# A change to a kernel

A Trainium2 kernel in raw Bass. Each change is traced through the code before it is run; then its result is given, and at the end why.

## The inputs

From the reference program:

~~~python
kernel_name = 'mk_xattn_ffn_d1_seqx_r8_d8a6bd'
~~~

The reference program's inputs, by name, type and shape:

~~~text
x: float32 [4, 512, 128]
ctx_1024: float32 [4, 154, 128]
mask_SxS2_ik0: int32 [512, 154]
L0_xattn_Wq: float32 [128, 128]
L0_xattn_bq: float32 [128]
L0_xattn_Wk: float32 [128, 128]
L0_xattn_bk: float32 [128]
L0_xattn_Wv: float32 [128, 128]
L0_xattn_bv: float32 [128]
L0_xattn_Wo: float32 [128, 128]
L0_xattn_bo: float32 [128]
L0_ffn_Wg: float32 [128, 16]
L0_ffn_W1: float32 [16, 128, 256]
L0_ffn_b1: float32 [16, 256]
L0_ffn_W11: float32 [16, 128, 256]
L0_ffn_b11: float32 [16, 256]
L0_ffn_W2: float32 [16, 256, 128]
L0_ffn_b2: float32 [16, 128]
L0_ffn_Ws1: float32 [128, 512]
L0_ffn_bs1: float32 [512]
L0_ffn_Ws11: float32 [128, 512]
L0_ffn_bs11: float32 [512]
L0_ffn_Ws2: float32 [512, 128]
L0_ffn_bs2: float32 [128]
~~~

## The kernel

This version passes the check below. Parts that the changes do not touch are left out, as marked.

~~~python
from contextlib import ExitStack
import concourse.bass as bass
from concourse import mybir
ALU = mybir.AluOpType
ACT = mybir.ActivationFunctionType
AX = mybir.AxisListType
F32 = mybir.dt.float32
F32R = mybir.dt.float32r
BF16 = mybir.dt.bfloat16
I32 = mybir.dt.int32
U32 = mybir.dt.uint32
P = 128
B, S, D = 4, 512, 128
NH, DK = 16, 8
SK = 154
SKP = 160
NG, HG = 4, 4
NE, H = 16, 256
NX = 18
NT = B * S // P
QT = S // P
TOK = B * S
EPS = 1e-5
MASKED = -float(2 ** 100)
BIG = 1e30
TILES = 2 * TOK // P + NE
SLOTS = TILES * P
RUN = TILES - 1
GROUPS = (0, 4, 5, 1, 6, 7, 2, 8, 9, 3, 10, 11)
FILL = 8
XW = D + 2
C_ID = 0
C_MQ = 128
C_MK = 129
C_SELM = 130
C_SELO = 134
C_EPS = 138
C_DESC = 139
C_UP = 155
C_T128 = 283
C_TILE = C_T128 + NE
C_SPARE = C_TILE + TILES
C_DEST = C_SPARE + TILES
C_QUAD = C_DEST + 2 * NT
C_ROW = C_QUAD + HG
C_FIRST = C_ROW + 1
C_LAST = C_FIRST + 1
C_END = C_LAST + 32
V_BQ, V_BK, V_B1, V_B11 = 0, 4, 8, 12
V_END = 16
CW = SKP + P
WE = 2 * H + 2 * D
WB = 2 * H + 4
WU = WB + D
RP = 5
RW = 8
RH = 3
RF = 8
class Chain:
    def __init__(self, eng, sem):
        self.eng, self.sem, self.base, self.i, self.per, self.k = eng, sem, 0, 0, 0, 0
    def then(self, ins):
        self.k += 1
        ins.then_inc(self.sem, 1)
        self.eng.wait_ge(self.sem, self.i * self.per + (self.base + self.k))
    def enter(self, i, per, first):
        self.base, self.i, self.per, self.k = self.base + self.k - first * per, i, per, 0
    def leave(self, end):
        assert self.k == self.per, (self.k, self.per)
        self.base, self.i, self.per, self.k = self.base + end * self.per, 0, 0, 0
def reach(eng, sem, i, per, k):
    if isinstance(i, int) and i * per + k <= 0:
        return
    eng.wait_ge(sem, i * per + k)
def first_of(i):
    return isinstance(i, int) and i == 0
def block_of(n):
    return 4 * GROUPS[n // 4] + n % 4
def rung(n):
    return sum(block_of(i) >= NE for i in range(n))
def build(nc, x, ctx_t, wq, wk, wv, wo, mask_q, mask_k, bias_cols, bv_rows, bo_rows, bs_rows, wg,
          w_shared, w_up, w_down, consts, out):
    stack = ExitStack()
    with stack:
        def sb(name, shape, dt=F32):
            return stack.enter_context(nc.sbuf_tensor(name, shape, dt))
        def sem(name):
            return stack.enter_context(nc.semaphore(name))
        slot_dram = nc.dram_tensor("slot_rows", (SLOTS, XW), F32, kind="Internal").ap()
        result_dram = nc.dram_tensor("result_rows", (SLOTS + 2 * TOK, D), F32, kind="Internal").ap()
        w_dram = nc.dram_tensor("w_biased", (NE, P, WU), F32, kind="Internal").ap()
        cst = sb("cst", [P, C_END])
        vec = sb("vec", [P, V_END])
        xs = sb("xs", [P, NT, D])
        x_hi, x_lo = sb("x_hi", [P, TOK], F32R), sb("x_lo", [P, TOK], F32R)
        bn, mv = sb("bn", [P, NT, 6]), sb("mv", [P, NT, 2])
        std, rstd, nmr = sb("std", [P, NT]), sb("rstd", [P, NT]), sb("nmr", [P, NT])
        xr = [sb(f"xr{k}", [P, NT, XW]) for k in range(2)]
        lg, top, one1, one2, scr2 = (sb(n, [P, NT, NE]) for n in ("lg", "top", "one1", "one2", "scr2"))
        m1, m2, mi, g1, g2, ex = (sb(n, [P, NT]) for n in ("m1", "m2", "mi", "g1", "g2", "ex"))
        sel = sb("sel", [P, NT, NE], BF16)
        cum, nb, thr = (sb(n, [P, B + 1, NE]) for n in ("cum", "nb", "thr"))
        end, delta, q_new, q_jump = (sb(n, [P, B, NE]) for n in ("end", "delta", "q_new", "q_jump"))
        q_last, q_step = sb("q_last", [P, B + 1, NE]), sb("q_step", [P, NE])
        rank, piece = sb("rank", [P, QT, NE]), sb("piece", [P, QT, NE])
        scr, past = sb("scr", [P, NE, NE]), sb("past", [P, B, NE])
        te_part, te_one, te_col = sb("te_part", [P, B]), sb("te_one", [P, B + 1]), sb("te_col", [P, 1])
        slot_f, slot = sb("slot_f", [P, 2, NT]), sb("slot", [P, 2, NT], U32)
        on_t = sb("on_t", [P, S])
        xn_b = on_t[:, :].rearrange("p (q d) -> p q d", q=QT)
        zero = sb("zero", [P, FILL * XW])
        table_in = sb("table_in", [P, 1])
        bsr = sb("bsr", [P, D])
        wg_s, wg_hl = sb("wg_s", [P, NE]), sb("wg_hl", [P, 2 * NE], F32R)
        w_raw = sb("w_raw", [P, 2, WE])
        up_b, one_b = sb("up_b", [P, P], BF16), sb("one_b", [P, P], BF16)
        w = sb("w", [P, 2, 2, 2 * H], F32R)
        wd = sb("wd", [P, NE, 2 * D])
        wr = sb("wr", [P, NE, WU])
        y_b = sb("y_b", [P, 2, D])
        attention = ExitStack()
        def sa(name, shape, dt=F32):
            return attention.enter_context(nc.sbuf_tensor(name, shape, dt))
        bor, row_nan = sa("bor", [P, D]), sa("row_nan", [P, QT])
        row_any, row_inv = sa("row_any", [P, QT]), sa("row_inv", [P, QT])
        wo_s, bvr, ctx_s = sa("wo_s", [P, D]), sa("bvr", [P, D]), sa("ctx_s", [P, B, CW])
        identb = sa("identb", [P, P], BF16)
        mq_b, mk_b = sa("mq_b", [P, QT, SK], BF16), sa("mk_b", [P, S], BF16)
        wq_hi, wq_lo = sa("wq_hi", [P, NG * P], F32R), sa("wq_lo", [P, NG * P], F32R)
        wk_hi, wk_lo = sa("wk_hi", [P, NG * P], F32R), sa("wk_lo", [P, NG * P], F32R)
        wv_hi, wv_lo = sa("wv_hi", [P, D], F32R), sa("wv_lo", [P, D], F32R)
        mbq, mbk = sa("mbq", [P, NG]), sa("mbk", [P, NG])
        mpad = sa("mpad", [P, 2, QT, P])
        vx, vl = sa("vx", [P, NH, 32]), sa("vl", [P, NG, HG, 32])
        c_hi, c_lo = sa("c_hi", [P, CW], F32R), sa("c_lo", [P, CW], F32R)
        k_part, k_stack = sa("k_part", [P, 2, SKP], F32R), sa("k_stack", [P, 2, SKP])
        ks, ksl = sa("ks", [P, NH, SKP], F32R), sa("ksl", [P, NG, HG, 32], F32R)
        v_all = sa("v_all", [P, 2, D])
        q_part, qs = sa("q_part", [P, 2, S], F32R), sa("qs", [P, NG, S], F32R)
        setup = ExitStack()
        def ss(name, shape, dt=F32):
            return setup.enter_context(nc.sbuf_tensor(name, shape, dt))
        wq_raw, wk_raw, wv_raw = ss("wq_raw", [P, NG * P]), ss("wk_raw", [P, NG * P]), ss("wv_raw", [P, D])
        mq_raw, mk_raw = ss("mq_raw", [P, QT, SK], I32), ss("mk_raw", [P, S], I32)
        setup.close()
        pf = sa("pf", [P, RP, S])
        o_s = sa("o_s", [P, S])
        rinv = sa("rinv", [P, QT, HG])
        on = sa("on", [P, QT, D])
        attention.close()
        te = sb("te", [1, TILES], I32)
        xg = sb("xg", [P, 2, 4, XW])
        wu = sb("wu", [P, RW, WU])
        x_t = sb("x_t", [P, 2, 4 * P])
        gate, dest = sb("gate", [P, TILES]), sb("dest", [P, TILES], U32)
        e_s, e_h = sb("e_s", [P, 2, H]), sb("e_h", [P, RH, H])
        yo = sb("yo", [P, 4, D])
        xo = sb("xo", [P, NT, 2, D])
        f_s, f_h = sb("f_s", [P, 2, S]), sb("f_h", [P, RF, S])
        ps = stack.enter_context(nc.psum_tensor("ps", [P, 8, 512], F32))
        Q_, M_, KS_, ST_, O_, T_ = 0, 1, 2, 4, 6, 7
        AB_, SUM_ = 2, (0, 6)
        TX_, A_, B_, Y_ = 0, 2, 4, 6
        (ld_x, ld_c, ld_w, ld_m, ld_ctx, ld_b, zeroed, dve_step, cleared, scanned, consts_done, whi_done, ln_var, ln_std, ln_step, normed, turned_mm, turned_hi, turned_lo, lgt_mm,
         xn_done, xt_done, xhi_done, xlo_done, ctx_hi_done, ctx_split, k_mm,
         k_part_done, k_stack_done, ks_done, ksl_done, v_mm, v_done, rinv_done, vx_done, vl_done, q_mm,
         q_part_done, qs_done, smax_mm, max_done, mt_mm, qmax_done, st_mm, exp_done, pv_mm, os_done, ot_mm,
         on_done, ont_mm, ont_done, x1_mm, x1_done, w_split, lg_done, ex_in, ex_done, copied, sel_done,
         rank_mm, rank_read, slots_done, sent, tile_known, te_summed, te_mm, a_mm, b_mm, silu_done, h_done, w2_mm,
         x2_done, tx_mm, xgt_done, meta_done, gate_mm, lin_mm, esilu_done, eh_done,
         ey_mm, yo_done, out_done, stored, ld_wk, ld_wq, ld_xr, ld_cr, ld_wr, pool_cleared, bias_done, wlo_done, scaled, wk_split, biased, w_kept, y_summed, ld_d) = (sem(n) for n in (
            "ld_x ld_c ld_w ld_m ld_ctx ld_b zeroed dve_step cleared scanned "
            "consts_done whi_done ln_var ln_std ln_step normed turned_mm turned_hi turned_lo lgt_mm "
            "xn_done xt_done xhi_done xlo_done ctx_hi_done ctx_split k_mm k_part_done "
            "k_stack_done ks_done ksl_done v_mm v_done rinv_done vx_done vl_done q_mm q_part_done qs_done smax_mm "
            "max_done mt_mm qmax_done st_mm exp_done pv_mm os_done ot_mm on_done ont_mm ont_done x1_mm x1_done "
            "w_split lg_done ex_in ex_done copied sel_done rank_mm rank_read slots_done sent tile_known te_summed te_mm a_mm b_mm "
            "silu_done h_done w2_mm x2_done tx_mm xgt_done meta_done "
            "gate_mm lin_mm esilu_done eh_done ey_mm yo_done out_done stored ld_wk ld_wq ld_xr ld_cr ld_wr pool_cleared bias_done wlo_done scaled wk_split biased w_kept y_summed ld_d").split())
        ld_f = [sem(f"ld_f{par}") for par in range(2)]
        ld_g = [sem(f"ld_g{par}") for par in range(2)]
        ld_u = [sem(f"ld_u{r}") for r in range(RW)]
        ld_r = [sem(f"ld_r{c}") for c in range(B)]
        returned = [sem(f"returned{r}") for r in range(4)]
        ident = cst[:, C_ID:C_ID + P]
        def up_weights(n):
            e = block_of(n)
            return wr[:, e, :] if e < NE else wu[:, rung(n) % RW, :]
        block = stack.enter_context(nc.Block())
        @block.sync
        def _(sp):
            sp.dma_start(xs[:, 0:QT, :], x[:, 0:QT, :]).then_inc(ld_x, 16)
            sp.dma_start(cst[:, :], consts).then_inc(ld_c, 16)
            sp.dma_start(wk_raw[:, :], wk).then_inc(ld_wk, 16)
            sp.dma_start(wq_raw[:, :], wq).then_inc(ld_wq, 16)
            sp.dma_start(vec[:, :], bias_cols).then_inc(ld_c, 16)
            sp.dma_start(ctx_s[:, 0:1, :], ctx_t[:, 0:1, :]).then_inc(ld_ctx, 16)
            sp.dma_start(mq_raw[:, :, :], mask_q).then_inc(ld_m, 16)
            sp.dma_start(mk_raw[:, :], mask_k).then_inc(ld_m, 16)
            for dst, src in ((wv_raw, wv), (bvr, bv_rows), (wg_s, wg)):
                sp.dma_start(dst[:, :], src).then_inc(ld_w, 16)
            sp.dma_start(xs[:, QT:NT, :], x[:, QT:NT, :]).then_inc(ld_xr, 16)
            sp.dma_start(ctx_s[:, 1:B, :], ctx_t[:, 1:B, :]).then_inc(ld_cr, 16)
            for dst, src in ((bor, bo_rows), (wo_s, wo)):
                sp.dma_start(dst[:, :], src).then_inc(ld_wr, 16)
            for e in range(2):
                sp.dma_start(w_raw[:, e, :], w_shared[e, :, :]).then_inc(ld_f[e], 16)
            sp.dma_start(bsr[:, :], bs_rows).then_inc(ld_b, 16)
            sp.dma_start(wd[:, :, :], w_down.rearrange("e p n -> p e n")).then_inc(ld_d, 16)
            sp.dma_start(wr[:, :, :], w_up.rearrange("e p n -> p e n")).then_inc(ld_d, 16)
            sp.wait_ge(pool_cleared, 1)
            sp.dma_start(slot_dram.rearrange("(p a s) n -> p a (s n)", p=P, s=FILL),
                         zero[:, :].unsqueeze(1).to_broadcast([P, TILES // FILL, FILL * XW])).then_inc(zeroed, 16)
            rows = slot_dram.rearrange("(g j p) n -> g p j n", p=P, j=4)
            def load_rows(g):
                if g >= 2:
                    sp.wait_ge(tx_mm, g - 1)
                    sp.wait_ge(meta_done, g - 1)
                sp.dma_start(xg[:, g % 2, :, :], rows[GROUPS[g]]).then_inc(ld_g[g % 2], 16)
            ring = [n for n in range(RUN) if block_of(n) >= NE]
            def load_weights(d):
                n = block_of(ring[d])
                e = sp.value_load(te[0:1, n:n + 1], min_val=0, max_val=NE - 1)
                if d >= RW:
                    sp.wait_ge(yo_done, ring[d - RW] + 1)
                sp.dma_start(wu[:, d % RW, :], w_dram[bass.ds(e, 1), :, :].rearrange("a p n -> (a p) n")
                             ).then_inc(ld_u[d % RW], 16)
# ... lines 228 to 236 left out
            d = RW
            for n in range(RUN):
                if n % 4 == 1 and n // 4 + 3 < TILES // 4:
                    load_rows(n // 4 + 3)
# ... lines 241 to 243 left out
            for r in range(4):
                sp.wait_ge(returned[r], (RUN - r + 3) // 4 * 16)
            pairs = result_dram[SLOTS:SLOTS + 2 * TOK, :].rearrange("(p t k) d -> p t k d", t=NT, k=2)
            for c in range(B):
# ... lines 248 to 254 left out
        def _(dve):
            chain = Chain(dve, dve_step)
            link = chain.then
            def statistics(tiles, rows):
                for t, row in zip(tiles, rows):
                    last = dve.bn_stats(bn[:, t, :], row)
                return last
            def block_statistics(c):
                tiles = range(QT * c, QT * c + QT)
                link(statistics(tiles, (xs[:, t, :] for t in tiles)))
                for t in tiles:
                    last = dve.bn_aggr(mv[:, t, :], bn[:, t, :])
                return last
            def scales(count, cols):
                dve.wait_ge(ln_std, count)
                link(dve.reciprocal(rstd[:, cols], std[:, cols]))
                dve.scalar_tensor_tensor(out=nmr[:, cols], in0=mv[:, cols, 0], scalar=-1.0, in1=rstd[:, cols],
                                         op0=ALU.mult, op1=ALU.mult).then_inc(scaled, 1)
            def norm_block(c):
                for t in range(QT):
                    last = dve.tensor_scalar(xn_b[:, t, :], xs[:, t, :], rstd[:, t:t + 1], nmr[:, t:t + 1],
                                             ALU.mult, ALU.add)
                last.then_inc(xn_done, 1)
            def batch_rows(b, nb, q):
                return xs[:, bass.ds((b + nb) * QT + q, 1), :].rearrange("p a d -> p (a d)")
            def batch_statistics(b, nb):
                reach(dve, x1_done, b, 1, nb + 1)
                statistics(range(QT), (batch_rows(b, nb, q) for q in range(QT))).then_inc(ln_step, 1)
                reach(dve, ln_step, b, 3, 3 * nb + 1)
                for q in range(QT):
                    last = dve.bn_aggr(mv[:, q, :], bn[:, q, :])
                last.then_inc(ln_var, 1)
# ... lines 287 to 299 left out
            def batch_low(b, nb):
                reach(dve, turned_hi, b, 1, nb + 1)
                tok = bass.ds((b + nb) * S, S)
                dve.tensor_tensor(x_lo[:, tok], ps[:, T_, :], x_hi[:, tok].bitcast(F32), ALU.subtract).then_inc(turned_lo, 1)
            def four(v, b):
                return v[:, QT * b:QT * b + QT]
            def four_rows(v, b):
                return four(v, b).unsqueeze(2).to_broadcast([P, QT, NE])
            desc = cst[:, C_DESC:C_DESC + NE].unsqueeze(1).to_broadcast([P, QT, NE])
            def largest(b, of, m, one):
                tiles = slice(QT * b, QT * b + QT)
                link(dve.tensor_reduce(four(m, b), of[:, tiles, :], AX.X, ALU.max))
                link(dve.tensor_tensor(one[:, tiles, :], of[:, tiles, :], four_rows(m, b), ALU.is_equal))
            def first_of_largest(b, one):
                tiles = slice(QT * b, QT * b + QT)
                link(dve.tensor_tensor(one[:, tiles, :], one[:, tiles, :], desc, ALU.mult))
                link(dve.tensor_reduce(four(mi, b), one[:, tiles, :], AX.X, ALU.max))
                link(dve.tensor_tensor(one[:, tiles, :], four_rows(mi, b), desc, ALU.is_equal))
            def read_logits(b):
                tiles = slice(QT * b, QT * b + QT)
                dve.wait_ge(lgt_mm, b + 1)
                parts = ps[:, M_, 0:2 * QT * NE].rearrange("p (t a e) -> p t a e", a=2, e=NE)
                link(dve.tensor_copy(lg[:, tiles, :], parts[:, :, 0, :]))
                dve.tensor_tensor(lg[:, tiles, :], parts[:, :, 1, :], lg[:, tiles, :], ALU.add).then_inc(lg_done, 1)
# ... lines 324 to 339 left out
            def gates(b):
                dve.wait_ge(ex_done, b + 1)
                link(dve.tensor_scalar(four(g2, b), four(ex, b), 1.0, None, ALU.add))
                link(dve.reciprocal(four(g1, b), four(g2, b)))
                tiles = slice(QT * b, QT * b + QT)
                dve.tensor_copy(xr[0][:, tiles, D:D + 1], four(g1, b).unsqueeze(2))
                dve.tensor_tensor(xr[1][:, tiles, D:D + 1], four(g1, b).unsqueeze(2), four(ex, b).unsqueeze(2), ALU.mult)
            def per_row(v):
                return v.unsqueeze(1).to_broadcast([P, QT, NE])
            def slots(b, step):
                tiles = slice(QT * b, QT * b + QT)
# ... lines 351 to 379 left out
            def next_blocks(b):
                dve.tensor_scalar(thr[:, b + 1, :], nb[:, b + 1, :], float(P), None, ALU.mult)
                link(dve.scalar_tensor_tensor(out=q_step[:, :], in0=delta[:, b, :], scalar=0.0, in1=q_jump[:, b, :],
                                              op0=ALU.is_gt, op1=ALU.mult))
                link(dve.tensor_tensor(q_last[:, b + 1, :], q_last[:, b, :], q_step[:, :], ALU.add))
            def tile_experts():
                link(dve.tensor_scalar(past[:, :, :], end[:, :, :], cst[:, C_ROW:C_ROW + 1], None, ALU.is_le))
                link(dve.tensor_reduce(te_part[:, :], past[:, :, :], AX.X, ALU.add))
                link(dve.scalar_tensor_tensor(out=te_one[:, 0:B], in0=past[:, :, NE - 1], scalar=-float(NE), in1=te_part[:, :],
                                              op0=ALU.mult, op1=ALU.add))
                dve.tensor_reduce(te_col[:, :], te_one[:, :], AX.X, ALU.add).then_inc(te_summed, 1)
            def low_block(c):
                dve.wait_ge(xhi_done, c + 1)
                dve.tensor_tensor(x_lo[:, c * S:(c + 1) * S], ps[:, T_, :],
                                  x_hi[:, c * S:(c + 1) * S].bitcast(F32), ALU.subtract).then_inc(xlo_done, 1)
            dve.memset(mpad[:, :, :, :], 0.0)
            for v, first in ((cum, 0), (nb, 1), (thr, P)):
                dve.memset(v[:, 0, :], float(first))
            dve.wait_ge(ld_x, 16)
            block_statistics(0).then_inc(ln_var, 1)
# ... lines 400 to 421 left out
            def other_lows():
                dve.wait_ge(whi_done, 4)
                for hi, lo, raw in ((wv_hi[:, :], wv_lo[:, :], wv_raw[:, :]),
                                    (wg_hl[:, 0:NE], wg_hl[:, NE:2 * NE], wg_s[:, :])):
                    last = dve.tensor_tensor(lo, raw, hi.bitcast(F32), ALU.subtract)
                last.then_inc(wlo_done, 1)
# ... lines 428 to 434 left out
            def empty_rows():
                link(dve.tensor_reduce(row_nan[:, :], mq_b[:, :, :], AX.X, ALU.max))
                link(dve.tensor_scalar(row_any[:, :], row_nan[:, :], 0.0, None, ALU.is_equal))
                link(dve.reciprocal(row_inv[:, :], row_any[:, :]))
                link(dve.tensor_tensor(row_nan[:, :], row_any[:, :], row_inv[:, :], ALU.mult))
                link(dve.tensor_scalar(row_nan[:, :], row_nan[:, :], -1.0, None, ALU.add))
            def add_bias(q):
                rows = xs[:, :, :].rearrange("p (b q) d -> p b q d", q=QT)[:, :, q, :]
                return dve.scalar_tensor_tensor(out=rows, in0=rows, scalar=row_nan[:, q:q + 1],
                                                in1=bor[:, :].unsqueeze(1).to_broadcast([P, B, D]),
                                                op0=ALU.add, op1=ALU.add)
            def key_stack(b, m):
                reach(dve, k_part_done, b, 4, m + 1)
                reach(dve, ks_done, b, 16, 4 * m - 4)
                dve.scalar_tensor_tensor(out=k_stack[:, m % 2, :], in0=ps[:, Q_, 0:SKP],
                                         scalar=vec[:, V_BK + m % 4:V_BK + m % 4 + 1], in1=k_part[:, m % 2, :].bitcast(F32),
                                         op0=ALU.add, op1=ALU.subtract).then_inc(k_stack_done, 1)
            def q_stack(b, m):
                reach(dve, q_part_done, b, 4, m + 1)
                reach(dve, st_mm, b, 20, 5 * m + 5 - 20)
                dve.scalar_tensor_tensor(out=qs[:, m % 4, :], in0=ps[:, Q_, :],
                                         scalar=vec[:, V_BQ + m % 4:V_BQ + m % 4 + 1], in1=q_part[:, m % 2, :].bitcast(F32),
                                         op0=ALU.add, op1=ALU.subtract).then_inc(qs_done, 1)
            def row_max(b, m, q):
                for a in range(2):
                    reach(dve, smax_mm, b, 32, 8 * m + 2 * q + a + 1)
                    dve.tensor_reduce(mpad[:, m % 2, q, 96 + 2 * a:98 + 2 * a],
                                      ps[:, KS_ + a, 0:2 * SK].rearrange("p (c k) -> p c k", c=2),
                                      AX.X, ALU.max, negate=True).then_inc(max_done, 1)
# ... lines 464 to 473 left out
            def value_rows(b, nb):
                reach(dve, v_mm, b, 1, nb + 1)
                reach(dve, vx_done, b, 4, 4 * nb)
                reach(dve, vl_done, b, 4, 4 * nb)
                dve.tensor_tensor(v_all[:, :, :], ps[:, M_, 0:2 * D].rearrange("p (a n) -> p a n", a=2),
                                  bvr[:, :].unsqueeze(1).to_broadcast([P, 2, D]), ALU.add).then_inc(v_done, 1)
            def add_attention(b, nb):
                reach(dve, x1_mm, b, 1, nb + 1)
                tiles = bass.ds((b + nb) * QT, QT)
                dve.tensor_tensor(xs[:, tiles, :], ps[:, T_, :].rearrange("p (q d) -> p q d", q=QT), xs[:, tiles, :],
                                  ALU.add).then_inc(x1_done, 1)
            def add_biases(i):
                rows = wr[:, 4 * i:4 * i + 4, WB:WB + D]
                dve.tensor_tensor(rows, rows, bsr[:, :].unsqueeze(1).to_broadcast([P, 4, D]), ALU.add).then_inc(biased, 1)
            def batch(b):
                last = b == B - 1
# ... lines 490 to 589 left out
            def add_shared(c):
                dve.wait_ge(w2_mm, 2 * c + 2)
                rows = xs[:, QT * c:QT * c + QT, :]
                dve.tensor_tensor(rows, ps[:, SUM_[c % 2], :].rearrange("p (q d) -> p q d", q=QT), rows,
                                  ALU.add).then_inc(x2_done, 1)
            def publish_tiles():
                dve.wait_ge(te_mm, 1)
                dve.tensor_copy(te[:, :], ps[0:1, M_, 0:TILES]).then_inc(tile_known, 1)
            last = B - 1
            gates(last - 1)
            slots(last - 1, 0)
            normalize(last, NG - 1)
            slots(last - 1, 1)
            linear_half(0)
            slots(last - 1, 2)
            slots(last - 1, 3)
            add_attention(last, 0)
            linear_half(1)
            batch_statistics(last, 0)
            linear_half(2)
            linear_half(3)
            batch_norm(last, 0)
            slots(last - 1, 4)
            linear_half(4)
            batch_low(last, 0)
            next_blocks(last - 1)
            linear_half(5)
            read_logits(last)
            for step in range(5):
                pick(last, step)
            linear_half(6)
            gates(last)
            linear_half(7)
            for step in range(5):
                slots(last, step)
            linear_half(8)
            tile_experts()
            linear_half(9)
            add_shared(0)
            publish_tiles()
            for k in range(10, 16):
                linear_half(k)
                if k == 13:
                    add_shared(1)
            add_shared(2)
            add_shared(3)
            def meta(g):
                dve.wait_ge(ld_g[g % 2], 16 * (g // 2) + 16)
                cols = slice(4 * g, 4 * g + 4)
                dve.tensor_copy(gate[:, cols].unsqueeze(2), xg[:, g % 2, :, D:D + 1])
                dve.tensor_tensor(dest[:, cols].unsqueeze(2), xg[:, g % 2, :, D + 1:D + 2],
                                  cst[:, C_SPARE + 4 * g:C_SPARE + 4 * g + 4].unsqueeze(2),
                                  ALU.max).then_inc(meta_done, 1)
            def hidden(n):
                dve.wait_ge(lin_mm, n + 1)
                if n >= RH:
                    dve.wait_ge(ey_mm, n - RH + 1)
                for c in range(2):
                    dve.wait_ge(esilu_done, 2 * n + c + 1)
                    cols = slice(P * c, P * c + P)
                    dve.scalar_tensor_tensor(out=e_h[:, n % RH, cols], in0=ps[:, B_ + n % 2, cols],
                                             scalar=up_weights(n)[:, 2 * H + 2 + c:2 * H + 3 + c], in1=e_s[:, n % 2, cols],
                                             op0=ALU.add, op1=ALU.mult).then_inc(eh_done, 1)
            def result(n):
                dve.wait_ge(ey_mm, n + 1)
                dve.wait_ge(meta_done, n // 4 + 1)
                if n >= 4:
                    dve.wait_ge(returned[n % 4], 16 * (n // 4))
                dve.tensor_tensor(y_b[:, n % 2, :], ps[:, Y_ + n % 2, 0:D], up_weights(n)[:, WB:WB + D],
                                  ALU.add).then_inc(y_summed, 1)
                dve.wait_ge(y_summed, n + 1)
                dve.tensor_scalar(yo[:, n % 4, :], y_b[:, n % 2, :], gate[:, n:n + 1], None,
                                  ALU.mult).then_inc(yo_done, 1)
            meta(0)
            for n in range(RUN + 2):
                if n < RUN:
                    hidden(n)
                if n >= 2:
                    result(n - 2)
                if n % 4 == 2 and n // 4 + 1 < TILES // 4:
                    meta(n // 4 + 1)
            for c in range(B):
                dve.wait_ge(ld_r[c], 16)
                rows = xs[:, QT * c:QT * c + QT, :]
                link(dve.tensor_tensor(rows, rows, xo[:, QT * c:QT * c + QT, 0, :], ALU.add))
                dve.tensor_tensor(rows, rows, xo[:, QT * c:QT * c + QT, 1, :], ALU.add).then_inc(out_done, 1)
        @block.gpsimd
        def _(pool):
            def key_stacks(b, m):
                reach(pool, k_stack_done, b, 4, m + 1)
                reach(pool, st_mm, b, 20, 5 * m + 5 - 20)
                for j in range(HG):
                    pool.tensor_scalar(ks[:, HG * (m % 4) + j, :], k_stack[:, m % 2, :],
                                       cst[:, C_SELM + j:C_SELM + j + 1],
                                       cst[:, C_SELO + j:C_SELO + j + 1], ALU.mult, ALU.add).then_inc(ks_done, 1)
                reach(pool, ks_done, b, 16, 4 * m + 4)
                pool.tensor_tensor(ksl[:, m % 4, :, :], ks[:, HG * (m % 4):HG * (m % 4) + HG, P:SKP].bitcast(F32),
                                   cst[:, C_LAST:C_LAST + 32].unsqueeze(1).to_broadcast([P, HG, 32]),
                                   ALU.add).then_inc(ksl_done, 1)
            def context_low(b):
                pool.wait_ge(ctx_hi_done, b + 1)
                pool.tensor_tensor(c_lo[:, :], ctx_s[:, b, :], c_hi[:, :].bitcast(F32), ALU.subtract).then_inc(ctx_split, 1)
            def values(b, m):
                reach(pool, v_done, b, 1, m // 4 + 1)
                reach(pool, pv_mm, b, 20, 5 * m + 5 - 20)
                cols = slice(32 * (m % 4), 32 * (m % 4) + 32)
                pool.tensor_copy(vx[:, HG * (m % 4):HG * (m % 4) + HG, 0:DK],
                                 v_all[:, 0, cols].rearrange("p (h d) -> p h d", d=DK)).then_inc(vx_done, 1)
                pool.tensor_tensor(vl[:, m % 4, :, 0:DK],
                                   v_all[:, 1, cols].rearrange("p (j d) -> p j d", d=DK),
                                   cst[:, C_QUAD:C_QUAD + HG].unsqueeze(2).to_broadcast([P, HG, DK]),
                                   ALU.mult).then_inc(vl_done, 1)
            def split_weights(e):
                pool.wait_ge(ld_f[e], 16)
                pool.tensor_copy(w[:, e, 0, :], w_raw[:, e, 0:2 * H]).then_inc(w_split, 1)
                pool.wait_ge(w_split, 2 * e + 1)
                pool.tensor_tensor(w[:, e, 1, :], w_raw[:, e, 0:2 * H], w[:, e, 0, :].bitcast(F32), ALU.subtract).then_inc(w_split, 1)
            def send(c, pairs):
                pool.wait_ge(slots_done, c + 1)
                pool.wait_ge(copied, c + 1)
                for i in pairs:
                    t, k = QT * c + i // 2, i % 2
                    pool.indirect_dma_start(out=slot_dram[:, :],
                                            out_offset=bass.IndirectOffsetOnAxis(ap=slot[:, k, t:t + 1], axis=0),
                                            in_=xr[k][:, t, :], in_offset=None).then_inc(sent, 16)
            def batch(b):
                last = b == B - 1
                for g in range(NG):
                    if not last or g + 2 < NG:
                        key_stacks(b, g + 2)
                    if not last or g + 1 < NG:
# ... lines 721 to 744 left out
            send(B - 1, range(2 * QT))
            for n in range(RUN):
                pool.wait_ge(yo_done, n + 1)
                pool.indirect_dma_start(out=result_dram[:, :],
                                        out_offset=bass.IndirectOffsetOnAxis(ap=dest[:, n:n + 1], axis=0),
                                        in_=yo[:, n % 4, :], in_offset=None).then_inc(returned[n % 4], 16)
        @block.scalar
        def _(act):
            def std_dev(cols):
                act.activation(std[:, cols], mv[:, cols, 1], ACT.Sqrt, bias=cst[:, C_EPS:C_EPS + 1]).then_inc(ln_std, 1)
            def batch_std(b, nb):
                reach(act, ln_var, b, 1, nb + 3)
                std_dev(slice(0, QT))
            def batch_high(b, nb):
                reach(act, turned_mm, b, 1, nb + 1)
                act.activation(x_hi[:, bass.ds((b + nb) * S, S)], ps[:, T_, :], ACT.Copy).then_inc(turned_hi, 1)
            def copy_rows(b, nb):
                for k in range(2):
                    last = act.activation(xr[k][:, bass.ds((b + nb) * QT, QT), 0:D], xn_b[:, :, :], ACT.Copy)
                last.then_inc(copied, 1)
            def gate_exp(b):
                act.wait_ge(ex_in, b + 1)
                act.activation(ex[:, QT * b:QT * b + QT], m2[:, QT * b:QT * b + QT], ACT.Exp).then_inc(ex_done, 1)
# ... lines 768 to 775 left out
            def high_block(c):
                act.wait_ge(xt_done, c + 1)
                act.activation(x_hi[:, c * S:(c + 1) * S], ps[:, T_, :], ACT.Copy).then_inc(xhi_done, 1)
# ... lines 779 to 788 left out
            def k_hi(b, m):
                reach(act, k_mm, b, 4, m + 1)
                reach(act, k_stack_done, b, 4, m - 1)
                act.activation(k_part[:, m % 2, :], ps[:, Q_, 0:SKP], ACT.Identity, bias=mbk[:, m % 4:m % 4 + 1],
                               scale=cst[:, C_MK:C_MK + 1]).then_inc(k_part_done, 1)
            def q_hi(b, m):
                reach(act, q_mm, b, 4, m + 1)
                reach(act, qs_done, b, 4, m - 1)
                act.activation(q_part[:, m % 2, :], ps[:, Q_, :], ACT.Identity, bias=mbq[:, m % 4:m % 4 + 1],
                               scale=cst[:, C_MQ:C_MQ + 1]).then_inc(q_part_done, 1)
            def q_max_rows(b, m):
                reach(act, mt_mm, b, 4, m + 1)
                act.activation(qs[96:128, m % 4, :], ps[96:128, M_, :], ACT.Copy).then_inc(qmax_done, 1)
            def exponent(b, g, t):
                n = 5 * g + t
                reach(act, st_mm, b, 20, n + 1)
                reach(act, pv_mm, b, 20, n + 1 - RP)
                act.activation(pf[:, n % RP, :], ps[:, ST_ + n % 2, :], ACT.Exp, scale=DK ** -0.5).then_inc(exp_done, 1)
            def context_high(b, nb):
                reach(act, k_mm, b, 4, 4 * nb)
                reach(act, v_mm, b, 1, nb)
                act.activation(c_hi[:, :], ctx_s[:, bass.ds(b + nb, 1), :].rearrange("p a n -> p (a n)"),
                               ACT.Copy).then_inc(ctx_hi_done, 1)
            def outputs(b, g):
                reach(act, pv_mm, b, 20, 5 * g + 5)
                reach(act, ot_mm, b, 4, g)
                act.activation(o_s[:, :], ps[:, O_, :], ACT.Copy).then_inc(os_done, 1)
            def turned_outputs(b, nb):
                reach(act, ont_mm, b, 1, nb + 1)
                reach(act, x1_mm, b, 1, nb)
                act.activation(on_t[:, :], ps[:, T_, :], ACT.Copy).then_inc(ont_done, 1)
# ... lines 820 to 851 left out
                        act.wait_ge(ln_var, 2)
                        std_dev(slice(QT, NT))
                    if b == 0 and g in (1, 2):
                        norm_rows(g + 1)
                    if g == 3 and last:
                        gate_exp(b - 1)
                    if g == 2 and b:
                        copy_rows(b, -1)
                    if g == 1 and b:
                        batch_std(b, -1)
            context_high(0, 0)
            act.wait_ge(ld_w, 48)
            for hi, raw in ((wv_hi[:, :], wv_raw), (wg_hl[:, 0:NE], wg_s)):
                act.activation(hi, raw[:, :], ACT.Copy).then_inc(whi_done, 1)
            high_block(0)
            act.wait_ge(bias_done, 1)
            k_hi(0, 0)
            q_hi(0, 0)
            act.activation(table_in[:, :], zero[:, 0:1], ACT.Exp)
            k_hi(0, 1)
            q_hi(0, 1)
            q_max_rows(0, 0)
            for b in range(B):
                batch(b)
            def silu(k):
                u = k % 4
                act.wait_ge(a_mm, k + 1)
                reach(act, h_done, 0, 0, k - 1)
                act.activation(f_s[:, k % 2, :], ps[:, AB_ + 2 * (k % 2), :], ACT.Silu,
                               bias=vec[:, V_B1 + u:V_B1 + u + 1]).then_inc(silu_done, 1)
            outputs(B - 1, NG - 1)
            silu(0)
            turned_outputs(B - 1, 0)
            silu(1)
            silu(2)
            silu(3)
            batch_std(B - 1, 0)
            silu(4)
            batch_high(B - 1, 0)
            silu(5)
            copy_rows(B - 1, 0)
            silu(6)
            silu(7)
            gate_exp(B - 1)
            for k in range(8, 16):
                silu(k)
            def x_group(g):
                act.wait_ge(tx_mm, g + 1)
                if g >= 2:
                    act.wait_ge(lin_mm, 4 * (g - 1))
                act.activation(x_t[:, g % 2, :], ps[:, TX_ + g % 2, :], ACT.Copy).then_inc(xgt_done, 1)
            def silu_tile(n):
                act.wait_ge(gate_mm, n + 1)
                for c in range(2):
                    if n >= 2:
                        act.wait_ge(eh_done, 2 * (n - 2) + c + 1)
                    cols = slice(P * c, P * c + P)
                    act.activation(e_s[:, n % 2, cols], ps[:, A_ + n % 2, cols], ACT.Silu,
                                   bias=up_weights(n)[:, 2 * H + c:2 * H + c + 1]).then_inc(esilu_done, 1)
            x_group(0)
            for n in range(RUN):
                silu_tile(n)
                if n % 4 == 1 and n // 4 + 1 < TILES // 4:
                    x_group(n // 4 + 1)
        @block.tensor
        def _(pe):
            def split_mm(out_ap, w_hi_ap, w_lo_ap, m_hi_ap, m_lo_ap, start=True, stop=True):
                pe.matmul(out_ap, w_hi_ap, m_hi_ap, start=start, stop=False)
                pe.matmul(out_ap, w_hi_ap, m_lo_ap, start=False, stop=False)
                return pe.matmul(out_ap, w_lo_ap, m_hi_ap, start=False, stop=stop)
            def turn_block(c):
                pe.wait_ge(xn_done, c + 1)
                if c >= 2:
                    pe.wait_ge(on_done, c - 1)
                for q in range(QT):
                    last = pe.transpose(ps[:, T_, P * q:P * q + P], xn_b[:, q, :], ident)
                last.then_inc(xt_done, 1)
            def keep_clock(count):
                for i in range(count):
                    pe.matmul(ps[:, ST_, 0:P], zero[:, 0:P], zero[:, P:2 * P], start=True, stop=True)
            pe.wait_ge(pool_cleared, 1)
            keep_clock(14)
            pe.wait_ge(ld_c, 32)
            def keys(b, m):
                reach(pe, ctx_split, b, 1, m // 4 + 1)
                reach(pe, qs_done, b, 4, m)
                w = slice(P * (m % 4), P * (m % 4) + P)
                split_mm(ps[:, Q_, 0:SKP], wk_hi[:, w], wk_lo[:, w], c_hi[:, 0:SKP], c_lo[:, 0:SKP]).then_inc(k_mm, 1)
            def queries(b, m):
                reach(pe, k_stack_done, b, 4, m + 1)
                if b == 0 and m >= NG:
                    pe.wait_ge(xlo_done, m // 4 + 1)
                tok = bass.ds(b * S + m // 4 * S, S)
                w = slice(P * (m % 4), P * (m % 4) + P)
                split_mm(ps[:, Q_, :], wq_hi[:, w], wq_lo[:, w], x_hi[:, tok], x_lo[:, tok]).then_inc(q_mm, 1)
            def values(b, nb):
                reach(pe, qmax_done, b, 4, 4 * nb)
                reach(pe, lg_done, b, 1, nb - 1)
                for a, w in enumerate((slice(0, P), slice(SKP, SKP + P))):
                    last = split_mm(ps[:, M_, D * a:D * a + D], c_hi[:, w], c_lo[:, w], wv_hi[:, :], wv_lo[:, :])
                last.then_inc(v_mm, 1)
            def score_rows(b, m, q):
                reach(pe, qs_done, b, 4, m + 1)
                reach(pe, ks_done, b, 16, 4 * m + 4)
                for a in range(2):
                    reach(pe, max_done, b, 32, 8 * m + 2 * q + a - 1)
                    o = ps[:, KS_ + a, 0:2 * SK].rearrange("p (c k) -> p c k", c=2)
                    h = HG * (m % 4) + 2 * a
                    pe.matmul(o, identb[:, :], mq_b[:, q:q + 1, :].to_broadcast([P, 2, SK]), start=True, stop=False)
                    pe.matmul(o, qs[0:96, m % 4, P * q:P * q + P], ks[0:96, h:h + 2, 0:SK],
# ... lines 962 to 1043 left out
            def turn_batch(b, nb):
                reach(pe, on_done, b, 4, 4 * nb + 4)
                for q in range(QT):
                    last = pe.transpose(ps[:, T_, P * q:P * q + P], on[:, q, :], ident)
                last.then_inc(ont_mm, 1)
            def project(b, nb):
                reach(pe, ont_done, b, 1, nb + 1)
                for q in range(QT):
                    last = pe.matmul(ps[:, T_, P * q:P * q + P], on_t[:, P * q:P * q + P], wo_s[:, :],
                                     start=True, stop=True)
                last.then_inc(x1_mm, 1)
# ... lines 1055 to 1121 left out
            for b in range(B):
                batch(b)
            def first(k):
                reach(pe, silu_done, 0, 0, k - 1)
                reach(pe, h_done, 0, 0, k - 1)
                e, u, tok = k % 4 // 2, k % 2, slice(k // 4 * S, k // 4 * S + S)
                for m, done in ((0, a_mm), (1, b_mm)):
                    cols = slice(H * m + P * u, H * m + P * u + P)
                    split_mm(ps[:, AB_ + 2 * (k % 2) + m, :], w[:, e, 0, cols], w[:, e, 1, cols], x_hi[:, tok],
                             x_lo[:, tok]).then_inc(done, 1)
            def second(c, tiles):
# ... lines 1133 to 1140 left out
                last.then_inc(w2_mm, 1)
            def tile_row():
                pe.wait_ge(te_summed, 1)
                pe.matmul(ps[:, M_, 0:TILES], te_col[:, :].to_broadcast([P, P]), ident[:, 0:TILES], start=True,
                          stop=True).then_inc(te_mm, 1)
            pe.wait_ge(w_split, 4)
            first(0)
            turn_out(B - 1, NG - 1)
            first(1)
            turn_batch(B - 1, 0)
            project(B - 1, 0)
            first(2)
            first(3)
            first(4)
            first(5)
            turn_normed(B - 1, 0)
            second(0, (0, 1))
            logits(B - 1, 0)
            second(0, (2, 3))
            first(6)
            first(7)
            rank_rows(B - 1)
            first(8)
            second(1, (0, 1))
            second(1, (2, 3))
            first(9)
            first(10)
            tile_row()
            first(11)
            second(2, (0, 1))
            second(2, (2, 3))
            for k in range(12, 16):
                first(k)
            second(3, (0, 1))
            second(3, (2, 3))
            def expert_of(n):
                i = block_of(n)
                return pe.value_load(te[0:1, i:i + 1], min_val=0, max_val=NE - 1) if i >= NE else i
            def turn_rows(g):
                pe.wait_ge(ld_g[g % 2], 16 + 16 * (g // 2))
                if g >= 2:
                    pe.wait_ge(xgt_done, g - 1)
                for j in range(4):
                    last = pe.transpose(ps[:, TX_ + g % 2, P * j:P * j + P], xg[:, g % 2, j, 0:D], ident)
                last.then_inc(tx_mm, 1)
            def up(n):
                g = n // 4
                weights, d = up_weights(n), rung(n)
                if block_of(n) >= NE:
                    pe.wait_ge(ld_u[d % RW], 16 * (d // RW) + 16)
                pe.wait_ge(xgt_done, g + 1)
                rows = x_t[:, g % 2, P * (n % 4):P * (n % 4) + P]
                if n >= 2:
                    pe.wait_ge(esilu_done, 2 * (n - 1))
                for c in range(2):
                    last = pe.matmul(ps[:, A_ + n % 2, P * c:P * c + P], weights[:, P * c:P * c + P], rows,
                                     start=True, stop=True)
                last.then_inc(gate_mm, 1)
                if n >= 2:
                    pe.wait_ge(eh_done, 2 * (n - 1))
                for c in range(2):
                    last = pe.matmul(ps[:, B_ + n % 2, P * c:P * c + P], weights[:, H + P * c:H + P * c + P], rows,
                                     start=True, stop=True)
                last.then_inc(lin_mm, 1)
            def down(n, e):
                pe.wait_ge(eh_done, 2 * n + 2)
                if n >= 2:
                    pe.wait_ge(yo_done, n - 1)
                o = ps[:, Y_ + n % 2, 0:D]
                for c in range(2):
                    last = pe.matmul(o, e_h[:, n % RH, P * c:P * c + P],
                                     wd[:, bass.ds(e, 1), D * c:D * c + D].rearrange("p a n -> p (a n)"),
                                     start=c == 0, stop=c == 1)
                last.then_inc(ey_mm, 1)
            pe.wait_ge(x2_done, B - 1)
            turn_rows(0)
            pe.wait_ge(x2_done, B)
            pe.wait_ge(tile_known, 1)
            pe.wait_ge(ld_d, 32)
            experts = {0: expert_of(0)}
            for n in range(RUN + 2):
                if n % 4 == 1 and n // 4 + 1 < TILES // 4:
                    turn_rows(n // 4 + 1)
                if n < RUN:
                    up(n)
                if 1 <= n < RUN:
                    experts[n] = expert_of(n)
                if n >= 2:
                    down(n - 2, experts.pop(n - 2))
def constants():
    import numpy as np
    c = np.zeros((P, C_END), np.float32)
    p = np.arange(P)
    c[:, C_ID:C_ID + P] = np.eye(P)
    c[:, C_MQ] = p // 32 == 1
    c[:, C_MK] = p // 32 == 2
    for j in range(HG):
        c[:, C_SELM + j] = (p < 96) & ((p % 32) // DK == j)
        c[:, C_SELO + j] = p == 96 + j
    c[:, C_EPS] = EPS
    for j in range(HG):
        c[:, C_QUAD + j] = p // 32 == j
    c[:, C_DESC:C_DESC + NE] = NE - np.arange(NE)
    c[:, C_UP:C_UP + P] = p[:, None] < p[None, :]
    e = np.arange(NE)
    c[:, C_T128:C_T128 + NE] = np.where(e > 0, P * e, -1)
    c[0:NE, C_FIRST] = e
    for i in range(32):
        c[96 + HG + min(i, SK - P), C_LAST + i] = 1
    c[:, C_TILE:C_TILE + TILES] = np.arange(TILES)
    c[:, C_SPARE:C_SPARE + TILES] = P * np.arange(TILES) + p[:, None]
    for k in range(2):
        c[:, C_DEST + NT * k:C_DEST + NT * k + NT] = SLOTS + 2 * (NT * p[:, None] + np.arange(NT)) + k
    c[:, C_ROW] = p
    return c
def kernel(x, ctx_1024, mask_SxS2_ik0, L0_xattn_Wq, L0_xattn_bq, L0_xattn_Wk, L0_xattn_bk, L0_xattn_Wv, L0_xattn_bv,
           L0_xattn_Wo, L0_xattn_bo, L0_ffn_Wg, L0_ffn_W1, L0_ffn_b1, L0_ffn_W11, L0_ffn_b11, L0_ffn_W2, L0_ffn_b2,
           L0_ffn_Ws1, L0_ffn_bs1, L0_ffn_Ws11, L0_ffn_bs11, L0_ffn_Ws2, L0_ffn_bs2):
    import numpy as np
    import concourse.bacc as bacc
    from concourse.bass_utils import run_bass_kernel_spmd
    def stacked(w):
        return np.tile(np.asarray(w).T.reshape(D, NG, 1, 32), (1, 1, 4, 1)).reshape(D, NG * P)
    def stacked_bias(v):
        return np.tile(np.asarray(v).reshape(NG, 1, 32), (1, 4, 1)).reshape(NG, P).T
    def halves(w):
        return np.stack([w[..., 0:H], w[..., H:2 * H]])
    ctx_t = np.zeros((D, B, CW), np.float32)
    c = np.asarray(ctx_1024).transpose(2, 0, 1)
    ctx_t[:, :, 0:SK] = c
    for j in range(HG):
        ctx_t[:, :, SKP + 32 * j:SKP + 32 * j + SK - P] = c[:, :, P:SK]
    mask = np.asarray(mask_SxS2_ik0)
    w1, w11 = halves(L0_ffn_Ws1), halves(L0_ffn_Ws11)
    def chunks(w):
        return np.asarray(w).reshape(-1, 2, P, D).transpose(0, 2, 1, 3).reshape(-1, P, 2 * D)
    b1, b11 = (halves(v).reshape(4, P).T for v in (L0_ffn_bs1, L0_ffn_bs11))
    biases = np.concatenate([np.asarray(v).reshape(NE, 2, P) for v in (L0_ffn_b1, L0_ffn_b11)], axis=1).transpose(0, 2, 1)
    b2 = np.tile(np.asarray(L0_ffn_b2).reshape(NE, 1, D), (1, P, 1))
    arrays = {
        "x": np.asarray(x).reshape(NT, P, D).transpose(1, 0, 2),
# ... lines 1282 to 1289 left out
        "bv_rows": np.tile(np.asarray(L0_xattn_bv), (P, 1)),
        "bo_rows": np.tile(np.asarray(L0_xattn_bo), (P, 1)),
        "bs_rows": np.tile(np.asarray(L0_ffn_bs2), (P, 1)),
# ... lines 1293 to 1300 left out
    aps = [nc.dram_tensor(name, a.shape, mybir.dt.from_np(a.dtype), kind="ExternalInput").ap()
           for name, a in arrays.items()]
    out = nc.dram_tensor("out", (P, NT, D), F32, kind="ExternalOutput").ap()
    build(nc, *aps, out)
    r = run_bass_kernel_spmd(nc, [arrays], core_ids=[0])
    return r.results[0]["out"].transpose(1, 0, 2).reshape(B, S, D)
~~~

## The check

Each version is built for the chip and then run in the instruction-level simulator with its race detector on. The run must end, and the outputs must be finite and agree with the reference within bounds. A version can fail by a data race, a semaphore race, a deadlock, NaN or inf, wrong values, a read of memory that it has not written, or a refusal by the build. The simulator fills memory that was never written with NaN and refuses most reads of bytes that still belong to an earlier tile.

## Change 1, to the kernel above

~~~diff
--- before.py
+++ after.py
@@ -54,7 +54,8 @@
 WU = WB + D
 RP = 5
 RW = 8
-RH = 3
+RH = 5
+LAG = 3
 RF = 8
 class Chain:
     def __init__(self, eng, sem):
@@ -153,7 +154,7 @@
         wu = sb("wu", [P, RW, WU])
         x_t = sb("x_t", [P, 2, 4 * P])
         gate, dest = sb("gate", [P, TILES]), sb("dest", [P, TILES], U32)
-        e_s, e_h = sb("e_s", [P, 2, H]), sb("e_h", [P, RH, H])
+        e_s, e_h = sb("e_s", [P, 4, H]), sb("e_h", [P, RH, H])
         yo = sb("yo", [P, 4, D])
         xo = sb("xo", [P, NT, 2, D])
         f_s, f_h = sb("f_s", [P, 2, S]), sb("f_h", [P, RF, S])
@@ -161,6 +162,12 @@
         Q_, M_, KS_, ST_, O_, T_ = 0, 1, 2, 4, 6, 7
         AB_, SUM_ = 2, (0, 6)
         TX_, A_, B_, Y_ = 0, 2, 4, 6
+        def hidden_half(bank, n, c):
+            first = H * (n // 2 % 2) + P * c
+            return ps[:, bank + n % 2, first:first + P]
+        def result_half(n):
+            first = D * (n // 2 % 2)
+            return ps[:, Y_ + n % 2, first:first + D]
         (ld_x, ld_c, ld_w, ld_m, ld_ctx, ld_b, zeroed, dve_step, cleared, scanned, consts_done, whi_done, ln_var, ln_std, ln_step, normed, turned_mm, turned_hi, turned_lo, lgt_mm,
          xn_done, xt_done, xhi_done, xlo_done, ctx_hi_done, ctx_split, k_mm,
          k_part_done, k_stack_done, ks_done, ksl_done, v_mm, v_done, rinv_done, vx_done, vl_done, q_mm,
@@ -647,25 +654,25 @@
                 for c in range(2):
                     dve.wait_ge(esilu_done, 2 * n + c + 1)
                     cols = slice(P * c, P * c + P)
-                    dve.scalar_tensor_tensor(out=e_h[:, n % RH, cols], in0=ps[:, B_ + n % 2, cols],
-                                             scalar=up_weights(n)[:, 2 * H + 2 + c:2 * H + 3 + c], in1=e_s[:, n % 2, cols],
+                    dve.scalar_tensor_tensor(out=e_h[:, n % RH, cols], in0=hidden_half(B_, n, c),
+                                             scalar=up_weights(n)[:, 2 * H + 2 + c:2 * H + 3 + c], in1=e_s[:, n % 4, cols],
                                              op0=ALU.add, op1=ALU.mult).then_inc(eh_done, 1)
             def result(n):
                 dve.wait_ge(ey_mm, n + 1)
                 dve.wait_ge(meta_done, n // 4 + 1)
                 if n >= 4:
                     dve.wait_ge(returned[n % 4], 16 * (n // 4))
-                dve.tensor_tensor(y_b[:, n % 2, :], ps[:, Y_ + n % 2, 0:D], up_weights(n)[:, WB:WB + D],
+                dve.tensor_tensor(y_b[:, n % 2, :], result_half(n), up_weights(n)[:, WB:WB + D],
                                   ALU.add).then_inc(y_summed, 1)
                 dve.wait_ge(y_summed, n + 1)
                 dve.tensor_scalar(yo[:, n % 4, :], y_b[:, n % 2, :], gate[:, n:n + 1], None,
                                   ALU.mult).then_inc(yo_done, 1)
             meta(0)
-            for n in range(RUN + 2):
+            for n in range(RUN + LAG):
                 if n < RUN:
                     hidden(n)
-                if n >= 2:
-                    result(n - 2)
+                if n >= LAG:
+                    result(n - LAG)
                 if n % 4 == 2 and n // 4 + 1 < TILES // 4:
                     meta(n // 4 + 1)
             for c in range(B):
@@ -903,10 +910,10 @@
             def silu_tile(n):
                 act.wait_ge(gate_mm, n + 1)
                 for c in range(2):
-                    if n >= 2:
-                        act.wait_ge(eh_done, 2 * (n - 2) + c + 1)
+                    if n >= 4:
+                        act.wait_ge(eh_done, 2 * (n - 4) + c + 1)
                     cols = slice(P * c, P * c + P)
-                    act.activation(e_s[:, n % 2, cols], ps[:, A_ + n % 2, cols], ACT.Silu,
+                    act.activation(e_s[:, n % 4, cols], hidden_half(A_, n, c), ACT.Silu,
                                    bias=up_weights(n)[:, 2 * H + c:2 * H + c + 1]).then_inc(esilu_done, 1)
             x_group(0)
             for n in range(RUN):
@@ -1190,23 +1197,23 @@
                     pe.wait_ge(ld_u[d % RW], 16 * (d // RW) + 16)
                 pe.wait_ge(xgt_done, g + 1)
                 rows = x_t[:, g % 2, P * (n % 4):P * (n % 4) + P]
-                if n >= 2:
-                    pe.wait_ge(esilu_done, 2 * (n - 1))
+                if n >= 4:
+                    pe.wait_ge(esilu_done, 2 * (n - 3))
                 for c in range(2):
-                    last = pe.matmul(ps[:, A_ + n % 2, P * c:P * c + P], weights[:, P * c:P * c + P], rows,
+                    last = pe.matmul(hidden_half(A_, n, c), weights[:, P * c:P * c + P], rows,
                                      start=True, stop=True)
                 last.then_inc(gate_mm, 1)
-                if n >= 2:
-                    pe.wait_ge(eh_done, 2 * (n - 1))
+                if n >= 4:
+                    pe.wait_ge(eh_done, 2 * (n - 3))
                 for c in range(2):
-                    last = pe.matmul(ps[:, B_ + n % 2, P * c:P * c + P], weights[:, H + P * c:H + P * c + P], rows,
+                    last = pe.matmul(hidden_half(B_, n, c), weights[:, H + P * c:H + P * c + P], rows,
                                      start=True, stop=True)
                 last.then_inc(lin_mm, 1)
             def down(n, e):
                 pe.wait_ge(eh_done, 2 * n + 2)
-                if n >= 2:
-                    pe.wait_ge(yo_done, n - 1)
-                o = ps[:, Y_ + n % 2, 0:D]
+                if n >= 4:
+                    pe.wait_ge(y_summed, n - 3)
+                o = result_half(n)
                 for c in range(2):
                     last = pe.matmul(o, e_h[:, n % RH, P * c:P * c + P],
                                      wd[:, bass.ds(e, 1), D * c:D * c + D].rearrange("p a n -> p (a n)"),
@@ -1218,15 +1225,15 @@
             pe.wait_ge(tile_known, 1)
             pe.wait_ge(ld_d, 32)
             experts = {0: expert_of(0)}
-            for n in range(RUN + 2):
+            for n in range(RUN + LAG):
                 if n % 4 == 1 and n // 4 + 1 < TILES // 4:
                     turn_rows(n // 4 + 1)
                 if n < RUN:
                     up(n)
                 if 1 <= n < RUN:
                     experts[n] = expert_of(n)
-                if n >= 2:
-                    down(n - 2, experts.pop(n - 2))
+                if n >= LAG:
+                    down(n - LAG, experts.pop(n - LAG))
 def constants():
     import numpy as np
     c = np.zeros((P, C_END), np.float32)
~~~

### Trace

1. The diff, hunk by hunk.
- `RH` 3 to 5, new `LAG = 3`: `e_h` becomes [P, 5, 256].
- `e_s` goes from 2 to 4 slots.
- New `hidden_half`: bank `bank + n % 2`, columns `256 * (n // 2 % 2) + 128 * c`. New `result_half`: bank `Y_ + n % 2`, columns `128 * (n // 2 % 2)`.
- `hidden` and `result` on VectorE read through the helpers; the loop runs to `RUN + LAG`, `result(n - 3)`.
- `silu_tile` on ScalarE: the wait on `eh_done` moves to tile n-4; slot `n % 4`.
- `up` on TensorE: waits on `esilu_done` and `eh_done` become `2 * (n - 3)` for n >= 4.
- `down`: `yo_done, n - 1` becomes `y_summed, n - 3` for n >= 4; the loop issues `down(n - 3)`.

2. Constants. TILES = 2*2048/128 + 16 = 48, RUN = 47, A_ = 2, B_ = 4, Y_ = 6. The largest `hidden_half` column is 256 + 128 + 128 = 512, the bank's width, so it is in bounds. `result_half` ends at 256. The local `first` inside the helpers does not touch TensorE's `first(k)`.

3. Placement by tile.
- n=0: A bank 2, columns 0:256; B bank 4; Y bank 6, columns 0:128.
- n=1: banks 3, 5, 7, low columns.
- n=2: bank 2, columns 256:512; bank 4, 256:512; bank 6, 128:256.
- n=3: banks 3, 5, 7, high columns.
- n=4: as n=0.
Addresses repeat with period 4, banks with period 2. All operands span 128 partitions, so all four quadrants.

4. SBUF space. `e_s` grows by 2*256*4 = 2048 bytes and `e_h` by 2048 bytes per partition. They are allocated after `attention.close()`; the full total depends on allocator padding and is not formed here.

5. Are the address-level waits right? `silu_tile(n)` increments `esilu_done` twice, so `esilu_done >= 2 * (n - 3)` means tiles 0..n-4 are read. For n=4 the value is 2, tile 0 finished, the same columns. For n=46 it is 86, tiles 0..42. Likewise `eh_done >= 2 * (n - 3)` frees the B columns of tile n-4, and `y_summed >= n - 3` is raised by the `tensor_tensor` that reads `result_half(n - 4)`. By address every overwrite follows its reader.

6. SBUF slots. `e_s[:, n % 4, cols]` was last read by `hidden(n - 4)` half c, whose increment is number `2 * (n - 4) + c + 1`; ScalarE waits for exactly that. `e_h[:, n % 5]` was read by `down(n - 5)`, and `dve.wait_ge(ey_mm, n - RH + 1)` covers it. `y_b[:, n % 2]` and `yo[:, n % 4]` keep their old slots and waits.

7. Does bank A get written while ScalarE reads it? TensorE order: trip 0 `up(0)`; trip 1 `turn_rows(1)`, `up(1)`; trip 2 `up(2)`; trip 3 `up(3)`, `down(0)`. In the passing code `up(2)` waited `esilu_done >= 2`, which put both `silu_tile(0)` reads of bank 2 before the write. Now `if n >= 4` skips that wait for n=2. The waits that remain before `up(2)`:
- `pe.wait_ge(xgt_done, 1)`: `x_group(0)`, issued on ScalarE before `silu_tile(0)`.
- `ld_u`: `block_of(2)` = 2 < 16, not waited.
- `turn_rows(1)` waits `ld_g[1] >= 16` only, since g < 2. That is a DMA issued by the sync queue; the printed `load_rows` has no wait for g < 2. Lines 228 to 236 and 241 to 243 of that queue are left out, but the printed `load_rows` waits on `tx_mm` and `meta_done` only for g >= 2, and the printed `load_weights` waits on `yo_done` only for d >= RW.
- `down(0)`, which waits `eh_done >= 2`, comes after `up(3)` now.
So `up(2)` writes bank 2 columns 256:512 with no order against `silu_tile(0)`, which reads bank 2 columns 0:256 once `gate_mm >= 1`.

8. Do disjoint columns make this safe? The Trainium skill, page "PSUM — Partial Sum Buffer", states that two engines on one bank and quadrant at once collide whether they touch the same bytes or disjoint columns, and that the guard must be by bank, not by address. The TensorE write and the ScalarE read in step 7 share bank 2 and all quadrants. This is an unordered pair on one bank, and it is missing by construction on every schedule.

9. The same pattern elsewhere in the first trips. `up(2)` second half writes bank 4 columns 256:512; `hidden(0)` reads bank 4 columns 0:256 after `lin_mm >= 1` and `esilu_done >= 1, 2`; the `eh_done` wait is skipped for n=2. `up(3)` does the same on banks 3 and 5 against tile 1.

10. A middle trip, n=20. `up(20)` writes bank 2 low columns and waits `esilu_done >= 34` (tile 16). The last reader of bank 2 is tile 18, count 38. The latest `down` before it is `down(16)` in trip 19, waiting `eh_done >= 34`, again tile 16. `xgt_done >= 6` is `x_group(5)`, issued after `silu_tile(17)`. Tile 18's read stays unordered with this write. The last `up`, n=46, waits for tile 42 while tile 44 shares the bank.

11. Bank Y. `down(2)` in trip 5 writes bank 6 columns 128:256 with no `y_summed` wait. It waits `eh_done >= 6`, `hidden(2)`, and `up(5)` waits `eh_done >= 4`. On VectorE `result(0)` is issued in trip 3, after `hidden(3)`, so neither wait reaches it. A third unordered pair, met later than step 7.

12. Accumulation bits. `down` issues `start=c == 0` then `stop=c == 1` back to back, with no other group on that bank in between. A start clears bits of the bank, not data, so the other half keeps its values. The `up` matmuls are single groups. Values are unaffected by the sharing.

13. Deadlock? `hidden(n)` waits `lin_mm >= n + 1` from `up(n)` and `down(n - 5)` from trip n-2. `result(n - 3)` waits `down(n - 3)` in trip n, which waits `hidden(n - 3)` and `result(n - 7)`, both earlier. Weight ring: `up(n)` needs load d, which waits `yo_done` of ring[d-8], at least eight tiles back, finished in trip n-5 or earlier. `meta(g + 1)` in trip 4g+2 precedes `result(4g + 4)` in trip 4g+7. `x_group(g)` waits `lin_mm >= 4 * (g - 1)`, unchanged. Every wait points backward in the printed lines.

14. Weighing. Bounds, slots, flags and wait cycles close. The address-level waits are correct, but tiles n and n-2 share a bank while TensorE waits only for tile n-4. The first such pair is the `up(2)` write to bank 2 against the `silu_tile(0)` read, certain in the ordering sense; banks 4, 3, 5 and 6 follow. A refusal for the extra 4 KiB is possible but unsupported by any total. The forecast is a PSUM bank conflict reported as a data race.

Verdict before the run: it fails with a data race (chance of passing: 22 in 100).

### Result

The version failed with a data race.

~~~text
PsumBankConflict: PSUM bank conflict (core 0): Activation READ(ps) and the earlier PE WRITE(ps) both use PSUM bank 2, partitions 0-31, and nothing orders them: the earlier instruction is PE instruction #1058 and engine Activation is only synchronized with PE instructions through #1046.
Prior Instruction I-5307 :  PE Matmult out=[dt.float32@ps_set+1408:[[4096, 128], [1, 128]]] in=[dt.float32@x_t_set+256:[[1024, 128], [1, 128]], dt.float32@wr_set+1416:[[10304, 128], [1, 128]]] start_tensor_calc=True stop_tensor_calc=True tile_size=(128, 128) tile_position=(0, 0)  update:S[gate_mm]++1
Current Instruction I-3261 : ACT Activation wait:S[gate_mm]>=1 out=[dt.float32@e_s_set:[[1024, 128], [1, 128]]] in=[dt.float32@ps_set+1024:[[4096, 128], [1, 128]], dt.float32@wr_set+512:[[10304, 128], [1, 1]], 1, 0] func=ActivationFunctionType.Silu  update:S[esilu_done]++1
~~~

## Why change 1 failed

Another version passed the same check. Against the failing version:

~~~diff
--- before.py
+++ after.py
@@ -162,12 +162,6 @@
         Q_, M_, KS_, ST_, O_, T_ = 0, 1, 2, 4, 6, 7
         AB_, SUM_ = 2, (0, 6)
         TX_, A_, B_, Y_ = 0, 2, 4, 6
-        def hidden_half(bank, n, c):
-            first = H * (n // 2 % 2) + P * c
-            return ps[:, bank + n % 2, first:first + P]
-        def result_half(n):
-            first = D * (n // 2 % 2)
-            return ps[:, Y_ + n % 2, first:first + D]
         (ld_x, ld_c, ld_w, ld_m, ld_ctx, ld_b, zeroed, dve_step, cleared, scanned, consts_done, whi_done, ln_var, ln_std, ln_step, normed, turned_mm, turned_hi, turned_lo, lgt_mm,
          xn_done, xt_done, xhi_done, xlo_done, ctx_hi_done, ctx_split, k_mm,
          k_part_done, k_stack_done, ks_done, ksl_done, v_mm, v_done, rinv_done, vx_done, vl_done, q_mm,
@@ -648,13 +642,12 @@
                                   cst[:, C_SPARE + 4 * g:C_SPARE + 4 * g + 4].unsqueeze(2),
                                   ALU.max).then_inc(meta_done, 1)
             def hidden(n):
-                dve.wait_ge(lin_mm, n + 1)
+                dve.wait_ge(esilu_done, 2 * n + 2)
                 if n >= RH:
                     dve.wait_ge(ey_mm, n - RH + 1)
                 for c in range(2):
-                    dve.wait_ge(esilu_done, 2 * n + c + 1)
                     cols = slice(P * c, P * c + P)
-                    dve.scalar_tensor_tensor(out=e_h[:, n % RH, cols], in0=hidden_half(B_, n, c),
+                    dve.scalar_tensor_tensor(out=e_h[:, n % RH, cols], in0=ps[:, A_ + n % 4, H + P * c:H + P * c + P],
                                              scalar=up_weights(n)[:, 2 * H + 2 + c:2 * H + 3 + c], in1=e_s[:, n % 4, cols],
                                              op0=ALU.add, op1=ALU.mult).then_inc(eh_done, 1)
             def result(n):
@@ -662,7 +655,7 @@
                 dve.wait_ge(meta_done, n // 4 + 1)
                 if n >= 4:
                     dve.wait_ge(returned[n % 4], 16 * (n // 4))
-                dve.tensor_tensor(y_b[:, n % 2, :], result_half(n), up_weights(n)[:, WB:WB + D],
+                dve.tensor_tensor(y_b[:, n % 2, :], ps[:, Y_ + n % 2, 0:D], up_weights(n)[:, WB:WB + D],
                                   ALU.add).then_inc(y_summed, 1)
                 dve.wait_ge(y_summed, n + 1)
                 dve.tensor_scalar(yo[:, n % 4, :], y_b[:, n % 2, :], gate[:, n:n + 1], None,
@@ -908,12 +901,12 @@
                     act.wait_ge(lin_mm, 4 * (g - 1))
                 act.activation(x_t[:, g % 2, :], ps[:, TX_ + g % 2, :], ACT.Copy).then_inc(xgt_done, 1)
             def silu_tile(n):
-                act.wait_ge(gate_mm, n + 1)
+                act.wait_ge(lin_mm, n + 1)
+                if n >= 4:
+                    act.wait_ge(eh_done, 2 * (n - 4) + 2)
                 for c in range(2):
-                    if n >= 4:
-                        act.wait_ge(eh_done, 2 * (n - 4) + c + 1)
                     cols = slice(P * c, P * c + P)
-                    act.activation(e_s[:, n % 4, cols], hidden_half(A_, n, c), ACT.Silu,
+                    act.activation(e_s[:, n % 4, cols], ps[:, A_ + n % 4, cols], ACT.Silu,
                                    bias=up_weights(n)[:, 2 * H + c:2 * H + c + 1]).then_inc(esilu_done, 1)
             x_group(0)
             for n in range(RUN):
@@ -1198,22 +1191,19 @@
                 pe.wait_ge(xgt_done, g + 1)
                 rows = x_t[:, g % 2, P * (n % 4):P * (n % 4) + P]
                 if n >= 4:
-                    pe.wait_ge(esilu_done, 2 * (n - 3))
-                for c in range(2):
-                    last = pe.matmul(hidden_half(A_, n, c), weights[:, P * c:P * c + P], rows,
-                                     start=True, stop=True)
-                last.then_inc(gate_mm, 1)
-                if n >= 4:
                     pe.wait_ge(eh_done, 2 * (n - 3))
                 for c in range(2):
-                    last = pe.matmul(hidden_half(B_, n, c), weights[:, H + P * c:H + P * c + P], rows,
+                    last = pe.matmul(ps[:, A_ + n % 4, P * c:P * c + P], weights[:, P * c:P * c + P], rows,
+                                     start=True, stop=True)
+                for c in range(2):
+                    last = pe.matmul(ps[:, A_ + n % 4, H + P * c:H + P * c + P], weights[:, H + P * c:H + P * c + P], rows,
                                      start=True, stop=True)
                 last.then_inc(lin_mm, 1)
             def down(n, e):
                 pe.wait_ge(eh_done, 2 * n + 2)
-                if n >= 4:
-                    pe.wait_ge(y_summed, n - 3)
-                o = result_half(n)
+                if n >= 2:
+                    pe.wait_ge(y_summed, n - 1)
+                o = ps[:, Y_ + n % 2, 0:D]
                 for c in range(2):
                     last = pe.matmul(o, e_h[:, n % RH, P * c:P * c + P],
                                      wd[:, bass.ds(e, 1), D * c:D * c + D].rearrange("p a n -> p (a n)"),
~~~

The offsets name the pair. `ps_set+1408` is 2·512 + 384, so bank 2, columns 384:512, which is `hidden_half(A_, 2, 1)`. `wr_set+1416` is 2·644 + 128. I-5307 is therefore the second gate matmul of `up(2)`. `ps_set+1024` with `gate_mm>=1` makes I-3261 the first read of `silu_tile(0)`, bank 2, columns 0:128.

`bank + n % 2` puts tiles n and n-2 in one bank, while the waits reach only tile n-4. The original `pe.wait_ge(esilu_done, 2 * (n - 1))` protected this pair; `if n >= 4` drops it for n=2.

The deciding rule is in the Trainium skill, "PSUM — Partial Sum Buffer": two engines on one bank and quadrant collide even at disjoint columns. The message applies it.

The repair cures the fault. Each tile owns bank `A_ + n % 4`, and its three users take turns. `silu_tile` waits `lin_mm, n + 1`, after all four matmuls. `hidden` waits `esilu_done, 2 * n + 2`. `up` waits `eh_done, 2 * (n - 3)`, the last reader of that bank. `down` waits `y_summed, n - 1`, the previous reader of its bank.

On a chip (not run), the page gives status 1004 and wrong reads when such accesses overlap.

The trace in hindsight. Step 7 decided it, naming the reported pair: the `up(2)` write against the `silu_tile(0)` read in bank 2. Step 8 supplied the rule. 

Step 7 rested partly on left-out sync lines; the message shows that they give this pair no order. Steps 11 and 13 also depended on them. The space doubt of steps 4 and 14 is settled, since the failing version built and ran. The further pairs of steps 9 to 11 (banks 2 to 6) were not reported, so the run does not confirm them. The passing version has none of them: it gives each tile one bank and waits `y_summed, n - 1` in `down`.

To carry over. When a change deepens a PSUM ring by packing two slots into one bank, check that each TensorE write waits for the last reader of that bank, not of those columns. Compare the period of the bank index with the distance that the wait reaches back.
